# A change to a kernel

A Trainium2 kernel in raw Bass. Each change is traced through the code before it is run; then its result is given, and at the end why.

## The inputs

From the reference program:

~~~python
kernel_name = 'mk_gnn_preln_d4_gnn_r64_3f06eb'
~~~

The reference program's inputs, by name, type and shape:

~~~text
x: float32 [100000, 64]
src: int32 [50000]
dst: int32 [50000]
L0_gnn_W1: float32 [64, 64]
L0_gnn_b1: float32 [64]
L0_gnn_W2: float32 [64, 64]
L0_gnn_b2: float32 [64]
L0_gnn_Wg: float32 [64, 128]
L0_gnn_bg: float32 [64]
L1_gnn_W1: float32 [64, 64]
L1_gnn_b1: float32 [64]
L1_gnn_W2: float32 [64, 64]
L1_gnn_b2: float32 [64]
L2_gnn_Wq: float32 [64, 64]
L2_gnn_Wk: float32 [64, 64]
L2_gnn_Wv: float32 [64, 64]
L3_gnn_W: float32 [64, 64]
L3_gnn_b: float32 [64]
L3_gnn_gamma: float32 [64]
L3_gnn_beta: float32 [64]
~~~

## The kernel

This version passes the check below. Parts that the changes do not touch are left out, as marked.

~~~python
from contextlib import ExitStack
import concourse.bass as bass
from concourse import mybir
ALU = mybir.AluOpType
ACT = mybir.ActivationFunctionType
AX_X = mybir.AxisListType.X
F32 = mybir.dt.float32
BF16 = mybir.dt.bfloat16
I32 = mybir.dt.int32
P = 128
D = 64
HEADS = 4
DH = D // HEADS
GB = 8
N_NODES = 100000
N_EDGES = 50000
NG = -(-N_NODES // (P * GB))
NG += -NG % 4
NROW = NG * P * GB
NBLK = NG * GB
U = 4
NT = -(-N_EDGES // P)
NT += -NT % U
NIT = NT // U
PAD_KEY = 1 << 20
PAY = D + HEADS
W2 = GB * D
HB = GB // 2
RB = 8
AHEAD = 3
BACK = 3
TP = NT // 4
S4 = 4
FULL = (NIT - AHEAD) // S4
(FIRST, CONV_A, CONV_GATE, CONV_B, CONV_RES, ATT_RES, ROUND_A, ROUND_B, ROUND_C, LAST) = range(10)
CONVS = (CONV_A, CONV_GATE, CONV_B, CONV_RES, ROUND_A, ROUND_B, ROUND_C, LAST)
ROUNDS = (ROUND_A, ROUND_B, ROUND_C, LAST)
READS_X = (FIRST, CONV_GATE, CONV_RES, ATT_RES, LAST)
WRITES_X = (CONV_GATE, CONV_RES, ATT_RES)
LN_RELU = (FIRST, CONV_GATE, CONV_RES, ATT_RES)
LINKS = {FIRST: 6, CONV_A: 2, CONV_GATE: 16, CONV_B: 2, CONV_RES: 9, ATT_RES: 9, ROUND_A: 10, ROUND_B: 10, ROUND_C: 10, LAST: 10}
def gnn_kernel(nc, x, src, dst, dst_row, src_row, wt, bias, out):
    with ExitStack() as ctx:
        def sb(name, shape, dt=F32):
            return ctx.enter_context(nc.sbuf_tensor(name, shape, dt))
        def ps(name, shape, dt=F32):
            return ctx.enter_context(nc.psum_tensor(name, shape, dt))
        def sem(name):
            return ctx.enter_context(nc.semaphore(name))
        table = [nc.dram_tensor(f"table{k}", [NROW, D], F32).ap() for k in range(10)]
        total = [nc.dram_tensor(f"total{k}", [NROW + P, D], F32).ap() for k in range(10)]
        sel_d = nc.dram_tensor("sel_d", [NG, P, 2 * GB * P], BF16).ap()
        payloads = [nc.dram_tensor(f"payload{q}", [NROW + P, PAY], F32).ap() for q in range(U)]
        payload = payloads[0]
        xres = [nc.dram_tensor(f"xres{k}", [NROW, D], F32).ap() for k in range(3)]
# ... lines 56 to 61 left out
        hi = sb("hi", [P, NT])
# ... lines 63 to 68 left out
        dinv = sb("dinv", [P, NBLK])
# ... lines 70 to 76 left out
        xt = sb("xt", [P, S4, W2])
# ... lines 78 to 80 left out
        aT = sb("aT", [P, 2, W2])
        z = sb("z", [P, S4, W2])
        sq = sb("sq", [P, 2, W2])
        xc = sb("xc", [P, S4, W2])
        gate = sb("gate", [P, 2, W2])
        xnew = sb("xnew", [P, S4, W2])
        tnew = sb("tnew", [P, S4, W2])
        mean = sb("mean", [P, S4, GB])
        var = sb("var", [P, S4, GB])
        std = sb("std", [P, S4, GB])
        rstd = sb("rstd", [P, S4, GB])
# ... lines 92 to 133 left out
        pA = [ps(f"pA{u}", [P, 512]) for u in range(2)]
# ... lines 135 to 144 left out
        NAMES = ("row_in pchain c1 c2 oht_ready oht_used flag_ready fast_wt "
# ... lines 146 to 158 left out
        x_in = [sem(f"x_in{u}") for u in range(S4)]
        t0_in = [sem(f"t0_in{u}") for u in range(S4)]
        raw_in = [sem(f"raw_in{u}") for u in range(S4)]
        st_t = [sem(f"st_t{u}") for u in range(S4)]
# ... lines 163 to 168 left out
        def grp(tab, g, w=D):
            return tab[0:NROW, :].rearrange("(g p s) d -> g p (s d)", p=P, s=GB)[bass.ds(g, 1) if not isinstance(g, int) else slice(g, g + 1)].rearrange("g p c -> p (g c)")
        def col(t, g):
            return t[:, bass.ds(g * GB, GB)].unsqueeze(2).to_broadcast([P, GB, D])
        def b3(ap):
            return ap.rearrange("p (s d) -> p s d", s=GB)
        def spread(ap):
            return ap.unsqueeze(2).to_broadcast([P, GB, D])
        def vec(k):
            return bsb[:, k, :].unsqueeze(1).to_broadcast([P, GB, D])
        def before(k, kinds):
            return NG * sum(1 for j in range(k) if j in kinds)
        def n_loads(k):
            return (k in CONVS) + (k in READS_X) + (k == CONV_GATE) + (k == ATT_RES)
        def loads_before(k):
            return 16 * (NG // 2) * sum(n_loads(j) for j in range(k))
        def n_tstores(k):
            return 1 if k in (LAST, CONV_RES) else 2
        def tstores_before(k):
            return 16 * (NG // 2) * sum(n_tstores(j) for j in range(k))
        def xstores_before(k):
            return 16 * (NG // 2) * sum(1 for j in range(k) if j in WRITES_X)
        KINDS = {ev: CONVS for ev in "f_agg f_add f_trans f_evac f_mm f_sel f_idx".split()}
# ... lines 192 to 197 left out
        PER_BATCH = ("f_idx",)
        def upto(ev, k, m):
            return (NIT if ev in PER_BATCH else NG) * sum(1 for j in range(k) if j in KINDS[ev]) + m + 1
        def after(eng, ev, k, m, lag=0):
            if isinstance(m, int) and m < lag:
                return
            eng.wait_ge(s[ev], upto(ev, k, m - lag))
        def landed(eng, sems, kinds, k, m, u, turn, each=1, lag=0):
            if isinstance(m, int) and m < lag:
                return
            eng.wait_ge(sems[u], 16 * (each * (turn - lag // S4 + 1) + NG // S4 * sum(dmas(j, kinds) for j in range(k))))
        def raw_before(k, q):
            return sum(1 for j in range(k) if j in CONVS) * len(range(q, NIT, S4))
        def dmas(j, kinds):
            return kinds.get(j, 0)
        X_LOADS = {k: 1 + U * (k == ATT_RES) for k in READS_X}
        T0_LOADS = {CONV_GATE: 1}
        OWN_LOADS = {k: 1 for k in CONVS}
        T_STORES = {k: 1 for k in range(10)}
        X_STORES = {k: 1 for k in WRITES_X}
        def x_part(k):
            return {CONV_GATE: 5, FIRST: 0, ATT_RES: 0}.get(k, 2)
        def steps(eng, k, body):
            lo = -(-(x_part(k) + 1 + S4) // S4)
            hi = FULL if k in CONVS else NG // S4
            for n in range(lo * S4):
                body(k, n, n % S4, n // S4)
            with eng.Fori(lo, hi) as it:
                for u in range(S4):
                    body(k, it * S4 + u, u, it)
            for n in range(hi * S4, NG + x_part(k) + 3):
                body(k, n, n % S4, n // S4)
        def at(n, u, it, off):
            m = n - off
            return (not isinstance(m, int)) or 0 <= m < NG, m, (u - off) % S4, it + (u - off) // S4
        ZERO_PAY = U * (NG + 1)
        SCATTERS = 16 * NIT
        def links_before(k):
            return sum(NG * LINKS[j] for j in range(k))
        LEAD = 3
        def edge_steps(eng, body):
            def static(n):
                return lambda off: (0 <= n + off < NT, (n + off) // U, (n + off) % U)
            def dynamic(t, q):
                return lambda off: (True, t + (q + off) // U, (q + off) % U)
            for n in range(-IDX_LEAD, U):
                body(static(n))
            with eng.Fori(1, NIT - 1) as t:
                for q in range(U):
                    body(dynamic(t, q))
            for n in range(NT - U, NT + 2):
                body(static(n))
        IDX_LEAD = LEAD
        def slot_scattered(eng, q, t, a=0):
            if not (isinstance(t, int) and t == 0 and a == 0):
                eng.wait_ge(scattered[q], SCATTERS * a + 16 * t)
        BIAS = {CONV_A: 0, CONV_GATE: 1, CONV_B: 2, CONV_RES: 3, ROUND_A: 4, ROUND_B: 4, ROUND_C: 4, LAST: 4}
        B_GATE, B_GAMMA, B_BETA = 5, 6, 7
        pG = pB[1]
        def y_bank(k, q):
            return pB[0] if k == CONV_GATE else pB[q % 2]
        @block.sync
        def _(sp):
# ... lines 261 to 276 left out
            def load(k, g, u, base):
                if k in CONVS:
                    sp.wait_ge(s["trans_done"], before(k, CONVS) + base * 2 + u + 1)
                    sp.dma_start(own[:, u, :], grp(total[k - 1], g)).then_inc(loaded[u], 16)
                if k in READS_X or k == CONV_GATE or k == ATT_RES:
                    sp.wait_ge(s["t_ready"], NG * k + base * 2 + u + 1)
                if k in READS_X:
                    a = x if k in (FIRST, CONV_GATE) else xres[WRITES_X.index(k) - 1 if k != LAST else 2]
                    sp.dma_start(xt[:, u, :], grp(a, g)).then_inc(loaded[u], 16)
                if k == CONV_GATE:
                    sp.dma_start(t0[:, u, :], grp(table[FIRST], g)).then_inc(loaded[u], 16)
                if k == ATT_RES:
                    sp.dma_start(pay_in[:, u, :], grp(payload, g)).then_inc(loaded[u], 16)
            def store(k, g, u, base):
                if k in WRITES_X:
                    sp.wait_ge(s["x_ready"], before(k, WRITES_X) + base * 2 + u + 1)
                    sp.dma_start(grp(xres[WRITES_X.index(k)], g), xnew[:, u, :]).then_inc(stored_x[u], 16)
                sp.wait_ge(s["t_ready"], NG * k + base * 2 + u + 3)
                if k == LAST:
                    sp.dma_start(grp(out, g), tnew[:, u, :]).then_inc(stored_t[u], 16)
                else:
                    sp.dma_start(grp(table[k], g), tnew[:, u, :]).then_inc(stored_t[u], 16)
                    if n_tstores(k) == 2:
                        sp.dma_start(grp(total[k], g), tnew[:, u, :]).then_inc(stored_t[u], 16)
            def edge_rows(k, t, a):
                rows = src_row if k == CONV_RES else dst_row
                for q in range(U):
                    sp.wait_ge(s["idx_ready"], NT * a + t * U + q + 1)
                    sp.dma_start(krow[:, q, :], rows[bass.ds(t * U + q, 1), :].rearrange("a e -> (a e)").partition_broadcast(P)).then_inc(krow_in[q], 16)
            sp.dma_start(rowlay, dst_row.rearrange("(c p) e -> p c e", p=TP)).then_inc(s["row_in"], 16)
            for j in range(2):
                for h in range(2):
                    sp.dma_start(wgp[h * D:(h + 1) * D, j, h * D:(h + 1) * D], wt[(5 + j) * D:(6 + j) * D, :]).then_inc(s["row_in"], 16)
            with sp.Fori(0, NG // 2) as h:
                for u in range(2):
                    sp.wait_ge(s["sel_made"], h * 2 + u + 1)
                    sp.dma_start(sel_d[bass.ds(h * 2 + u, 1)].rearrange("a p c -> p (a c)"), sel[:, u].rearrange("p k n -> p (k n)")).then_inc(sel_out[u], 16)
            for u in range(2):
                sp.wait_ge(sel_out[u], 16 * (NG // 2))
            def fast(k, n, u, it):
                if k in CONVS:
                    live, m, q, turn = at(n, u, it, 0)
                    if live:
                        after(sp, "f_sel", k, m, S4)
                        sp.dma_start(sel[:, q].rearrange("p k n -> p (k n)"), sel_d[m:m + 1].rearrange("a p c -> p (a c)") if isinstance(m, int) else sel_d[bass.ds(m, 1)].rearrange("a p c -> p (a c)")).then_inc(sel_in[q], 16)
                        after(sp, "f_add", k, m, S4)
                        sp.dma_start(own[:, q, :], grp(table[k - 1], m)).then_inc(own_in[q], 16)
                if k == CONV_GATE:
                    live, m, q, turn = at(n, u, it, 0)
                    if live:
                        after(sp, "f_cat", k, m, S4)
                        sp.dma_start(t0[:, q, :], grp(table[FIRST], m)).then_inc(t0_in[q], 16)
                if k in READS_X:
                    live, m, q, turn = at(n, u, it, max(0, x_part(k) - 2))
                    if live:
                        after(sp, "f_out" if k == LAST else "f_x" if k in WRITES_X else "f_sqin", k, m, S4)
                        a = x if k in (FIRST, CONV_GATE) else xres[WRITES_X.index(k) - 1 if k != LAST else 2]
                        sp.dma_start(xt[:, q, :], grp(a, m)).then_inc(x_in[q], 16)
                        if k == ATT_RES:
                            sp.dma_start(pay_in[:, q, :], grp(payload, m)).then_inc(x_in[q], 16)
                            after(sp, "f_pay", k, m, 2)
                            for j in range(1, U):
                                sp.dma_start(pay_more[:, j - 1, q % 2, :], grp(payloads[j], m)).then_inc(x_in[q], 16)
                live, m, q, turn = at(n, u, it, x_part(k) + 2)
                if live:
                    if k in WRITES_X:
                        after(sp, "f_x", k, m)
                        sp.dma_start(grp(xres[WRITES_X.index(k)], m), xnew[:, q, :]).then_inc(st_x[q], 16)
                    after(sp, "f_out", k, m)
                    sp.dma_start(grp(out if k == LAST else table[k], m), tnew[:, q, :]).then_inc(st_t[q], 16)
            def pass_stored(eng, sems, kinds, k):
                for q in range(S4):
                    eng.wait_ge(sems[q], 16 * (NG // S4) * sum(dmas(j, kinds) for j in range(k + 1)))
            sp.wait_ge(s["flag_ready"], 1)
            even = sp.value_load(flag[0:1, 0:1], min_val=0, max_val=1)
            with sp.If(even == 1):
                for k in range(10):
                    steps(sp, k, fast)
                    pass_stored(sp, st_t, T_STORES, k)
                    if k in WRITES_X:
                        pass_stored(sp, st_x, X_STORES, k)
                    if k == CONV_RES:
                        with sp.Fori(0, NIT) as t:
                            edge_rows(k, t, 0)
                        for q in range(U):
# ... lines 362 to 385 left out
        def _(pool):
# ... lines 387 to 395 left out
            def gather(k, a, n, q, t):
                pool.wait_ge(s["idx_ready"], NT * a + U * t + q + 1 + U)
                pool.wait_ge(s["sum_done"], NT * a + U * t + q + 1)
                pool.sem_inc(s["go"], 1)
                if k == CONV_RES:
                    pool.indirect_dma_start(msg[:, q, 0:D], None, table[k], bass.IndirectOffsetOnAxis(ap=idx_g[:, q, 0:1], axis=0)).then_inc(gathered[q], 16)
                    pool.indirect_dma_start(msg[:, q, D:2 * D], None, table[k], bass.IndirectOffsetOnAxis(ap=idx_g[:, q, 1:2], axis=0)).then_inc(gathered[q], 16)
                else:
                    pool.indirect_dma_start(msg[:, q, 0:D], None, table[k], bass.IndirectOffsetOnAxis(ap=idx_g[:, q, 0:1], axis=0)).then_inc(gathered[q], 16)
            def scatter(k, a, q, t, apart=False):
                pool.wait_ge(s["sum_used"], NT * a + U * t + q + 1 + U)
                if apart:
                    slot_scattered(pool, q, t, a)
                elif q:
                    pool.wait_ge(scattered[q - 1], SCATTERS * a + 16 * t + 16)
                else:
                    pool.wait_ge(scattered[U - 1], SCATTERS * a + 16 * t)
                w = PAY if k == CONV_RES else D
                pool.sem_inc(s["go"], 1)
                pool.indirect_dma_start(payloads[q if apart else 0] if k == CONV_RES else total[k], bass.IndirectOffsetOnAxis(ap=idx_s[:, q:q + 1], axis=0),
                                        summed[:, q, 0:w], None, compute_op=ALU.add).then_inc(scattered[q], 16)
# ... lines 417 to 420 left out
            def edge_pass(k, a):
                for q in range(LEAD):
                    gather(k, a, q, q, 0)
                with pool.Fori(0, NIT - 1) as t:
                    for q in range(U):
                        gather(k, a, None, (q + LEAD) % U, t + (q + LEAD) // U)
                        scatter(k, a, q, t)
                for q in range(U):
                    if q + LEAD < U:
                        gather(k, a, None, q + LEAD, NIT - 1)
                    scatter(k, a, q, NIT - 1)
            def fast_gather(k, b, slot):
                q = slot % S4
                after(pool, "f_agg", k, b, RB - BACK)
                if isinstance(b, int) and S4 <= b < RB - BACK:
                    pool.wait_ge(raw_in[q], 16 * U * (b // S4 + raw_before(k, q)))
                pool.sem_inc(s["go"], 1)
                nc.gpsimd.tensor_copy(idx_f[:, q, :], row["src"][:, bass.ds(b * U, U)]).then_inc(s["f_idx"], 1)
                after(pool, "f_idx", k, b)
                pool.sem_inc(s["go"], 1)
                for j in range(U):
                    pool.indirect_dma_start(ring[:, slot * U + j, :], None, table[k - 1], bass.IndirectOffsetOnAxis(ap=idx_f[:, q, j:j + 1], axis=0)).then_inc(raw_in[q], 16)
            def add_payloads(k, m, q, turn):
                landed(pool, x_in, X_LOADS, k, m, q, turn, each=X_LOADS[k])
                pool.sem_inc(s["go"], 1)
                for j in range(U - 1):
                    ins = nc.gpsimd.tensor_tensor(pay_in[:, q, :], pay_in[:, q, :], pay_more[:, j, q % 2, :], ALU.add)
                    if j < U - 2:
                        ins.then_inc(s["chp"], 1)
                        pool.wait_ge(s["chp"], m * (U - 2) + j + 1)
                        pool.sem_inc(s["go"], 1)
                ins.then_inc(s["f_pay"], 1)
            def fast_edge(tile):
                live, t, q = tile(LEAD)
                if live:
                    gather(CONV_RES, 0, None, q, t)
                live, t, q = tile(-1)
                if live:
                    scatter(CONV_RES, 0, q, t, apart=True)
# ... lines 460 to 462 left out
            with pool.If(even == 1):
                for k in range(10):
                    if k in CONVS:
                        for q in range(S4):
                            pool.wait_ge(st_t[q], 16 * (NG // S4) * k)
                        for b in range(RB):
                            fast_gather(k, b, b)
# ... lines 470 to 474 left out
                    if k == CONV_RES:
                        for q in range(S4):
                            pool.wait_ge(st_t[q], 16 * (NG // S4) * (k + 1))
                        pool.wait_ge(s["zero_pay"], 16 * ZERO_PAY)
                        edge_steps(pool, fast_edge)
# ... lines 480 to 491 left out
        def _(act):
# ... lines 493 to 498 left out
            act.wait_ge(s["deg_done"], 1)
            nc.scalar.activation(root[:, 0:NBLK // 2], pA[0][:, 0:NBLK // 2], ACT.Sqrt, bias=1.0).then_inc(s["root_done"], 1)
            nc.scalar.activation(root[:, NBLK // 2:NBLK], pA[1][:, 0:NBLK // 2], ACT.Sqrt, bias=1.0).then_inc(s["root_done"], 1)
            def step(k, h, u):
                n = h * 2 + u
                if k in CONVS:
                    c = before(k, CONVS)
                    act.wait_ge(s["trans_done"], c + n + 3)
                    act.wait_ge(s["y_ready"], c + n - 1 + 2)
                    nc.scalar.copy(aT[:, u, :], pA[u][:]).then_inc(s["aT_ready"], 1)
                if k == CONV_GATE:
                    act.wait_ge(s["catT_psum"], n + 1)
                    act.wait_ge(s["g_ready"], n + 1)
                    nc.scalar.copy(catT[:, u, 0:HB, :].rearrange("p a b -> p (a b)"), pC[0][:]).then_inc(s["catT_ready"], 1)
                    nc.scalar.copy(catT[:, u, HB:GB, :].rearrange("p a b -> p (a b)"), pC[1][:]).then_inc(s["catT_ready"], 1)
                    act.wait_ge(s["gate_ready"], n * 2 + 1)
                    nc.scalar.activation(gate[:, u, :], gate[:, u, :], ACT.Sigmoid).then_inc(s["gate_ready"], 1)
                if k in LN_RELU or k in ROUNDS:
                    c = before(k, LN_RELU + ROUNDS)
                    act.wait_ge(s["sq_ready"], 2 * (c + n) + 1)
                    nc.scalar.activation(sq[:, u, :], xc[:, u, :], ACT.Square).then_inc(s["std_ready"], 1)
                    act.wait_ge(s["sq_ready"], 2 * (c + n) + 2)
                    nc.scalar.activation(std[:, u, :], var[:, u, :], ACT.Sqrt).then_inc(s["std_ready"], 1)
            def edge_q(t, q):
                m = U * t + q
                act.wait_ge(s["hT_done"], m + 1)
                act.wait_ge(s["qkv_done"], m + 1)
                nc.scalar.copy(msgT[:, q, :], pB[q % 2][:, 0:P]).then_inc(s["hT_ready"], 1)
                act.wait_ge(s["qkv_done"], m + 1 + U)
                nc.scalar.copy(qs[:, q, :], pC[q % 2][:, 0:D]).then_inc(s["q_ready"], 1)
            def edge_exp(t, q):
                act.wait_ge(s["att_ready"], U * t + q + 1)
                nc.scalar.activation(pay[:, q, D:PAY], attc[:, q, :], ACT.Exp).then_inc(s["exp_ready"], 1)
            def edge_sums(k, a, t, q):
                act.wait_ge(s["sum_done"], NT * a + U * t + q + 1 + U)
                slot_scattered(act, q, t, a)
                w = PAY if k == CONV_RES else D
                nc.scalar.copy(summed[:, q, 0:w], pA[q % 2][:, 0:w]).then_inc(s["sum_used"], 1)
            def edge(k, a, t):
                for q in range(U):
                    if k == CONV_RES:
                        edge_q(t, q)
                        edge_exp(t, q)
                    edge_sums(k, a, t, q)
            def fast_edge(tile):
                live, t, q = tile(1)
                if live:
                    edge_q(t, q)
                live, t, q = tile(0)
                if live:
                    edge_exp(t, q)
                live, t, q = tile(-1)
                if live:
                    edge_sums(CONV_RES, 0, t, q)
            def fast_select(k, n, u, it):
                live, m, q, turn = at(n, u, it, -1)
                if live and k in CONVS:
                    landed(act, sel_in, OWN_LOADS, k, m, q, turn)
                    after(act, "f_agg", k, m, 2)
                    nc.scalar.copy(sel32[:, q % 2].rearrange("p k n -> p (k n)"), sel[:, q].rearrange("p k n -> p (k n)")).then_inc(s["f_sel"], 1)
            def fast(k, n, u, it):
                r = x_part(k) + 1
                live, m, q, turn = at(n, u, it, r)
                if live and k in LN_RELU + ROUNDS:
                    after(act, "f_var", k, m)
                    nc.scalar.activation(std[:, q, :], var[:, q, :], ACT.Sqrt).then_inc(s["f_std"], 1)
                fast_select(k, n, u, it)
                if k == CONV_GATE:
                    live, m, q, turn = at(n, u, it, 3)
                    if live:
                        after(act, "f_gtr", k, m)
                        after(act, "f_gmm", k, m, 1)
                        nc.scalar.copy(hhT[:, 0:HB, :].rearrange("p a b -> p (a b)"), pD[0][:])
                        nc.scalar.copy(hhT[:, HB:GB, :].rearrange("p a b -> p (a b)"), pD[1][:]).then_inc(s["f_gev"], 1)
                    live, m, q, turn = at(n, u, it, 4)
                    if live:
                        after(act, "f_gin", k, m)
                        nc.scalar.activation(gate[:, q % 2, :], gate[:, q % 2, :], ACT.Sigmoid).then_inc(s["f_gate"], 1)
                live, m, q, turn = at(n, u, it, r)
                if live and k in KINDS["f_pre"]:
                    after(act, "f_pre", k, m)
                    landed(act, st_t, T_STORES, k, m, q, turn, lag=S4)
                    for j in range(GB):
                        ins = nc.scalar.mul(tnew[:, q, j * D:(j + 1) * D], xc[:, q, j * D:(j + 1) * D], dinv[:, bass.ds(m * GB + j, 1)])
                    ins.then_inc(s["f_out"], 1)
                live, m, q, turn = at(n, u, it, 1)
                if live and k in CONVS:
                    after(act, "f_trans", k, m)
                    after(act, "f_mm", k, m, 2)
                    nc.scalar.copy(aT[:, q % 2, :], pA[q % 2][:]).then_inc(s["f_evac"], 1)
                live, m, q, turn = at(n, u, it, x_part(k))
                if live and k in LN_RELU + ROUNDS:
                    after(act, "f_z" if k in ROUNDS else "f_sqin", k, m)
                    after(act, "f_var", k, m, 2)
                    nc.scalar.activation(sq[:, q % 2, :], (z if k in ROUNDS else xc)[:, q, :], ACT.Square).then_inc(s["f_sq"], 1)
            act.sem_inc(s["sum_used"], U)
            act.wait_ge(s["flag_ready"], 1)
            even = act.value_load(flag[0:1, 0:1], min_val=0, max_val=1)
            with act.If(even == 1):
                for k in range(10):
                    if k in CONVS:
                        fast_select(k, -1, -1, 0)
                    steps(act, k, fast)
                    if k == CONV_RES:
                        edge_steps(act, fast_edge)
            with act.Else():
              for k in range(10):
                with act.Fori(0, NG // 2) as h:
                    for u in range(2):
                        step(k, h, u)
                if k != LAST:
                    with act.Fori(0, NIT) as t:
                        edge(k, k, t)
        @block.vector
        def _(dve):
            links = [0]
            def link(ins, name="dchain"):
                links[0] += 1
                ins.then_inc(s[name], 1)
                dve.wait_ge(s[name], links[0])
            nc.vector.memset(zeros[:], 0.0)
            nc.vector.memset(wqkv[:], 0.0)
            nc.vector.memset(wround[:], 0.0)
# ... lines 622 to 640 left out
            def onehots(t):
                for q in range(U):
                    n = t * U + q
                    dve.wait_ge(s["oh_used"], n + 1)
                    nc.vector.tensor_scalar(onehot_lo[:, q, :], iota_b[:, 0:P], lo[:, bass.ds(n, 1)], None, ALU.is_equal).then_inc(s["oh_ready"], 1)
                    nc.vector.tensor_scalar(onehot_hi[:, q, :], iota_b[:], hi[:, bass.ds(n, 1)], None, ALU.is_equal).then_inc(s["oh_ready"], 1)
            with dve.Fori(0, NIT) as t:
                onehots(t)
# ... lines 649 to 715 left out
            dve.wait_ge(s["root_done"], 2)
            nc.vector.reciprocal(dinv[:], root[:]).then_inc(s["norm_done"], 1)
            dve.wait_ge(s["norm_done"], 1)
            def step(k, h, u):
# ... lines 720 to 723 left out
                def link(ins):
                    made[0] += 1
                    ins.then_inc(s["chain"], 1)
                    dve.wait_ge(s["chain"], base + made[0])
# ... lines 728 to 730 left out
                if k in CONVS:
                    dve.wait_ge(s["y_ready"], before(k, CONVS) + n + 1 + 2)
                    ins = nc.vector.tensor_tensor(zt, b3(pB[u][:]), col(dinv, g), ALU.mult)
                    link(ins)
# ... lines 735 to 737 left out
                def out_free():
                    dve.wait_ge(stored_t[u], tstores_before(k) + 16 * n_tstores(k) * h)
                def x_free():
                    dve.wait_ge(stored_x[u], xstores_before(k) + 16 * h)
                if k in (CONV_A, CONV_B):
                    out_free()
                    nc.vector.scalar_tensor_tensor(b3(tnew[:, u, :]), zt, 0.0, col(dinv, g), ALU.max, ALU.mult).then_inc(s["t_ready"], 1)
                if k == CONV_GATE:
                    h0 = cat[:, u, :, 1, :]
                    hh = cat[:, u, :, 0, :]
                    link(nc.vector.tensor_tensor(h0, b3(t0[:, u, :]), col(root, g), ALU.mult))
                    nc.vector.scalar_tensor_tensor(hh, zt, 0.0, h0, ALU.max, ALU.add).then_inc(s["cat_ready"], 1)
                    dve.wait_ge(s["g_ready"], n + 1 + 1)
                    nc.vector.tensor_tensor(b3(gate[:, u, :]), b3(pD[u][:]), vec(B_GATE), ALU.add).then_inc(s["gate_ready"], 1)
                    dve.wait_ge(s["gate_ready"], n * 2 + 2)
                    link(nc.vector.tensor_tensor(zt, hh, b3(gate[:, u, :]), ALU.mult))
# ... lines 754 to 772 left out
                if k in LN_RELU or k in ROUNDS:
# ... lines 774 to 776 left out
                    link(nc.vector.tensor_scalar(m, m, 1.0 / D, None, ALU.mult))
                    nc.vector.tensor_tensor(xct, ln, spread(m), ALU.subtract).then_inc(s["sq_ready"], 1)
                    dve.wait_ge(s["std_ready"], 2 * c + 1)
                    link(nc.vector.tensor_reduce(v, b3(sq[:, u, :]), AX_X, ALU.add))
# ... lines 781 to 783 left out
                if k in LN_RELU:
                    if k != CONV_RES:
                        link(nc.vector.tensor_tensor(r, r, dinv[:, bass.ds(g * GB, GB)], ALU.mult))
                    out_free()
                    nc.vector.scalar_tensor_tensor(b3(tnew[:, u, :]), xct, 0.0, spread(r), ALU.max, ALU.mult).then_inc(s["t_ready"], 1)
                if k in ROUNDS:
                    link(nc.vector.tensor_tensor(xct, xct, spread(r), ALU.mult))
# ... lines 791 to 793 left out
                    last = col(dinv, g) if k != LAST else x_in
                    nc.vector.tensor_tensor(b3(tnew[:, u, :]), xct, last, ALU.mult if k != LAST else ALU.add).then_inc(s["t_ready"], 1)
                while made[0] < LINKS[k]:
                    made[0] += 1
# ... lines 798 to 818 left out
            def target(a, t, q):
                slot_scattered(dve, q, t, a)
                nc.vector.tensor_scalar(idx_s[:, q:q + 1], pos[:, q:q + 1], spare[:, 0:1], None, ALU.add)
            def edge_weights(t, q):
                n = U * t + q
                dve.wait_ge(s["q_ready"], n + 1)
                nc.vector.tensor_tensor(qk[:, q, :], qs[:, q, :], pC[q % 2][:, D:2 * D], ALU.mult).then_inc(s["achain"], 1)
                dve.wait_ge(s["achain"], 2 * n + 1)
                nc.vector.tensor_reduce(att[:, q, :], qk[:, q, :].rearrange("p (h d) -> p h d", h=HEADS), AX_X, ALU.add).then_inc(s["achain"], 1)
                dve.wait_ge(s["achain"], 2 * n + 2)
                nc.vector.tensor_scalar(attc[:, q, :], att[:, q, :], -10.0, 10.0, ALU.max, ALU.min).then_inc(s["att_ready"], 1)
                dve.wait_ge(s["exp_ready"], n + 1)
                nc.vector.tensor_tensor(pay[:, q, 0:D].rearrange("p (h d) -> p h d", h=HEADS),
                                        pC[q % 2][:, 2 * D:3 * D].rearrange("p (h d) -> p h d", h=HEADS),
                                        pay[:, q, D:PAY].unsqueeze(2).to_broadcast([P, HEADS, DH]), ALU.mult).then_inc(s["pay_ready"], 1)
            def edge(k, a, t):
                for q in range(U):
                    edge_index(k, a, t, q)
                    if k == CONV_RES:
                        edge_weights(t, q)
            def fast_edge(tile):
                live, t, q = tile(IDX_LEAD)
                if live:
                    edge_index(CONV_RES, 0, t, q, late=True)
                live, t, q = tile(0)
                if live:
                    target(0, t, q)
                    edge_weights(t, q)
            dve.sem_inc(s["idx_ready"], U)
            dve.sem_inc(s["t_ready"], 2)
            dve.wait_ge(s["mask"], 4)
            def linker(name, k, m, per):
                made = [0]
                start = CHAINS[name](k) + m * per
                def link(ins):
                    made[0] += 1
                    assert made[0] <= per
                    ins.then_inc(s[name], 1)
                    dve.wait_ge(s[name], start + made[0])
                return link
            Z_LINKS = {CONV_A: 2, CONV_B: 2, CONV_GATE: 3, CONV_RES: 2, ATT_RES: 3, ROUND_A: 1, ROUND_B: 1, ROUND_C: 1, LAST: 1}
            X_LINKS = {k: 3 if k == CONV_GATE else 2 for k in LN_RELU}
            N_LINKS = {k: 2 for k in LN_RELU} | {CONV_RES: 1} | {k: 3 for k in ROUNDS} | {LAST: 4}
            CHAINS = {"chz": lambda k: NG * sum(Z_LINKS.get(j, 0) for j in range(k)),
                      "chx": lambda k: NG * sum(X_LINKS.get(j, 0) for j in range(k)),
                      "chr": lambda k: NG * sum(1 for j in range(k) if j in LN_RELU + ROUNDS),
                      "chn": lambda k: NG * sum(N_LINKS.get(j, 0) for j in range(k))}
            def fast(k, n, u, it):
                live, m, q, turn = at(n, u, it, x_part(k) + 1)
                if live and k in LN_RELU + ROUNDS:
                    link = linker("chr", k, m, 1)
                    after(dve, "f_sq", k, m)
                    after(dve, "f_std", k, m, S4)
                    link(nc.vector.tensor_reduce(var[:, q, :], b3(sq[:, q % 2, :]), AX_X, ALU.add))
                    nc.vector.tensor_scalar(var[:, q, :], var[:, q, :], 1.0 / D, 1e-5, ALU.mult, ALU.add).then_inc(s["f_var"], 1)
                live, m, q, turn = at(n, u, it, 0)
                if live and k in CONVS:
                    after(dve, "f_agg", k, m)
                    after(dve, "f_trans", k, m, 2)
                    landed(dve, own_in, OWN_LOADS, k, m, q, turn)
                    nc.vector.tensor_tensor(asum[:, q % 2, :], pC[q % 2][:], own[:, q, :], ALU.add).then_inc(s["f_add"], 1)
                live, m, q, turn = at(n, u, it, x_part(k) + 1)
                if live and k in LN_RELU + ROUNDS:
                    link = linker("chn", k, m, N_LINKS[k])
                    r = rstd[:, q, :]
                    after(dve, "f_std", k, m)
                    link(nc.vector.reciprocal(r, std[:, q, :]))
                    if k in LN_RELU:
                        if k != CONV_RES:
                            link(nc.vector.tensor_tensor(r, r, dinv[:, bass.ds(m * GB, GB)], ALU.mult))
                        landed(dve, st_t, T_STORES, k, m, q, turn, lag=S4)
                        nc.vector.scalar_tensor_tensor(b3(tnew[:, q, :]), b3(xc[:, q, :]), 0.0, spread(r), ALU.max, ALU.mult).then_inc(s["f_out"], 1)
                    else:
                        if k != LAST:
                            after(dve, "f_out", k, m, S4)
                        link(nc.vector.tensor_tensor(b3(xc[:, q, :]), b3(z[:, q, :]), spread(r), ALU.mult))
                        link(nc.vector.tensor_tensor(b3(xc[:, q, :]), b3(xc[:, q, :]), vec(B_GAMMA), ALU.mult))
                        ins = nc.vector.tensor_tensor(b3(xc[:, q, :]), b3(xc[:, q, :]), vec(B_BETA), ALU.add)
                        if k == LAST:
                            link(ins)
                            landed(dve, x_in, X_LOADS, k, m, q, turn)
                            landed(dve, st_t, T_STORES, k, m, q, turn, lag=S4)
                            nc.vector.tensor_tensor(tnew[:, q, :], xc[:, q, :], xt[:, q, :], ALU.add).then_inc(s["f_out"], 1)
                        else:
                            ins.then_inc(s["f_pre"], 1)
                live, m, q, turn = at(n, u, it, 2)
                if live and k in CONVS:
                    link = linker("chz", k, m, Z_LINKS[k])
                    zt = b3(z[:, q, :])
                    after(dve, "f_mm", k, m)
                    if k in ROUNDS:
                        after(dve, "f_sq", k, m, S4)
                    link(nc.vector.tensor_tensor(zt, b3(y_bank(k, q)[:]), col(dinv, m), ALU.mult))
                    if k in ROUNDS:
                        nc.vector.tensor_tensor(zt, zt, bcent[:].unsqueeze(1).to_broadcast([P, GB, D]), ALU.add).then_inc(s["f_z"], 1)
                    else:
                        link(nc.vector.tensor_tensor(zt, zt, vec(BIAS[k]), ALU.add))
                    if k in (CONV_A, CONV_B):
                        landed(dve, st_t, T_STORES, k, m, q, turn, lag=S4)
                        nc.vector.scalar_tensor_tensor(b3(tnew[:, q, :]), zt, 0.0, col(dinv, m), ALU.max, ALU.mult).then_inc(s["f_out"], 1)
                    if k == CONV_GATE:
                        landed(dve, t0_in, T0_LOADS, k, m, q, turn)
                        after(dve, "f_gtr", k, m, S4)
                        link(nc.vector.tensor_tensor(b3(h0[:, q, :]), b3(t0[:, q, :]), col(root, m), ALU.mult))
                        nc.vector.scalar_tensor_tensor(hh[:, q, :], z[:, q, :], 0.0, h0[:, q, :], ALU.max, ALU.add).then_inc(s["f_cat"], 1)
                if k == CONV_GATE:
                    live, m, q, turn = at(n, u, it, 4)
                    if live:
                        after(dve, "f_gmm", k, m)
                        nc.vector.tensor_tensor(b3(gate[:, q % 2, :]), b3(pG[:]), vec(B_GATE), ALU.add).then_inc(s["f_gin"], 1)
                live, m, q, turn = at(n, u, it, x_part(k))
                if live and k in LN_RELU:
                    link = linker("chx", k, m, X_LINKS[k])
                    landed(dve, x_in, X_LOADS, k, m, q, turn, each=X_LOADS[k])
                    if k in WRITES_X:
                        landed(dve, st_x, X_STORES, k, m, q, turn, lag=S4)
                    if k == CONV_GATE:
                        after(dve, "f_gate", k, m)
                        link(nc.vector.tensor_tensor(hh[:, q, :], hh[:, q, :], gate[:, q % 2, :], ALU.mult))
                        nc.vector.tensor_tensor(xnew[:, q, :], hh[:, q, :], xt[:, q, :], ALU.add).then_inc(s["f_x"], 1)
                    if k == CONV_RES:
                        nc.vector.scalar_tensor_tensor(xnew[:, q, :], z[:, q, :], 0.0, xt[:, q, :], ALU.max, ALU.add).then_inc(s["f_x"], 1)
                    if k == ATT_RES:
                        lz = linker("chz", k, m, Z_LINKS[k])
                        after(dve, "f_pay", k, m)
                        pin = pay_in[:, q, :].rearrange("p (s c) -> p s c", s=GB)
                        lz(nc.vector.tensor_scalar(rden[:, q, :, :], pin[:, :, D:PAY], 1e-8, None, ALU.add))
                        lz(nc.vector.reciprocal(rden[:, q, :, :], rden[:, q, :, :]))
                        for hd in range(HEADS):
                            ins = nc.vector.tensor_tensor(b3(z[:, q, :])[:, :, hd * DH:(hd + 1) * DH], pin[:, :, hd * DH:(hd + 1) * DH],
                                                          rden[:, q, :, hd:hd + 1].to_broadcast([P, GB, DH]), ALU.mult)
                        lz(ins)
                        nc.vector.tensor_tensor(xnew[:, q, :], z[:, q, :], xt[:, q, :], ALU.add).then_inc(s["f_x"], 1)
                    if k in WRITES_X:
                        after(dve, "f_x", k, m)
                    xn = b3((xt if k == FIRST else xnew)[:, q, :])
                    link(nc.vector.tensor_reduce(mean[:, q, :], xn, AX_X, ALU.add))
                    link(nc.vector.tensor_scalar(mean[:, q, :], mean[:, q, :], 1.0 / D, None, ALU.mult))
                    after(dve, "f_out", k, m, S4)
                    nc.vector.tensor_tensor(b3(xc[:, q, :]), xn, spread(mean[:, q, :]), ALU.subtract).then_inc(s["f_sqin"], 1)
            dve.wait_ge(s["flag_ready"], 1)
            even = dve.value_load(flag[0:1, 0:1], min_val=0, max_val=1)
            with dve.If(even == 1):
                for k in range(10):
                    steps(dve, k, fast)
                    if k == CONV_RES:
                        edge_steps(dve, fast_edge)
            with dve.Else():
              for k in range(10):
                with dve.Fori(0, NG // 2) as h:
                    for u in range(2):
                        step(k, h, u)
                if k != LAST:
                    with dve.Fori(0, NIT) as t:
                        edge(k, k, t)
        @block.tensor
        def _(pe):
            pe.sem_inc(s["trans_done"], 2)
            pe.sem_inc(s["y_ready"], 2)
            pe.sem_inc(s["g_ready"], 1)
            pe.sem_inc(s["sum_done"], U)
            pe.sem_inc(s["qkv_done"], U)
            pe.sem_inc(s["oh_used"], U)
            def count(t, start=False, stop=False):
                for q in range(U):
                    n = t * U + q
                    pe.wait_ge(s["oh_ready"], 2 * n + 2)
                    for hf in range(2):
                        ins = nc.tensor.matmul(pA[hf][:, 0:NBLK // 2], onehot_lo[:, q, :], onehot_hi[:, q, hf * NBLK // 2:(hf + 1) * NBLK // 2],
                                               start=start and q == 0, stop=stop and q == U - 1, skip_group_check=True)
                    ins.then_inc(s["oh_used"], 1)
                if stop:
                    pe.wait_ge(s["oh_used"], NT + U)
                    pe.sem_inc(s["deg_done"], 1)
# ... lines 993 to 1022 left out
            def edge_products(a, t, q):
                m = U * t + q
                nc.tensor.transpose(pB[q % 2][:, 0:P], msg[:, q, :], ident[:]).then_inc(s["hT_done"], 1)
                pe.wait_ge(s["hT_ready"], m + 1)
                nc.tensor.matmul(pC[q % 2][:, 0:3 * D], msgT[:, q, :], wqkv[:], start=True, stop=True).then_inc(s["qkv_done"], 1)
            def edge_sum(k, a, t, q):
                m = U * t + q
                if k == CONV_RES:
                    pe.wait_ge(s["pay_ready"], m + 1)
                w = PAY if k == CONV_RES else D
                pe.wait_ge(s["sum_used"], NT * a + m + U - 1)
                nc.tensor.matmul(pA[q % 2][:, 0:w], eq[:, q, :], pay[:, q, :] if k == CONV_RES else msg[:, q, 0:D],
                                 start=True, stop=True).then_inc(s["sum_done"], 1)
            def edge(k, a, t):
                for q in range(U):
                    n = NT * a + U * t + q
                    c = 1 if a > CONV_RES else 0
                    pe.wait_ge(gathered[q], 16 * NIT * (a + c) + (t + 1) * (32 if k == CONV_RES else 16))
                    pe.wait_ge(s["idx_ready"], n + 1 + U)
                    if k == CONV_RES:
                        edge_products(a, t, q)
                    edge_sum(k, a, t, q)
            def fast_edge(tile):
                live, t, q = tile(1)
                if live:
                    pe.wait_ge(gathered[q], 32 * (t + 1))
                    edge_products(0, t, q)
                live, t, q = tile(0)
                if live:
                    edge_sum(CONV_RES, 0, t, q)
# ... lines 1053 to 1064 left out
            pe.wait_ge(s["root_done"], 2)
            nc.tensor.matmul(pA[0][:, 0:2], ones[:], checks[:, 0:2], start=True, stop=True).then_inc(s["c2"], 1)
            spots = [pe.alloc_register(f"spot{j}") for j in range(2 * GB)]
            Y_USED = {CONV_A: "f_out", CONV_B: "f_out", CONV_GATE: "f_cat", CONV_RES: "f_x"} | {k: "f_z" for k in ROUNDS}
            columns = ring[:].rearrange("p t c -> p (t c)")
            def fast(k, n, u, it):
# ... lines 1071 to 1089 left out
                if live and k in CONVS:
                    after(pe, "f_add", k, m)
                    after(pe, "f_evac", k, m, 2)
                    for j in range(HB):
                        ins = nc.tensor.transpose(pA[q % 2][:, j * P:(j + 1) * P], asum[:, q % 2, j * P:(j + 1) * P], ident[:])
                    ins.then_inc(s["f_trans"], 1)
                live, m, q, turn = at(n, u, it, 2)
                if live and k in CONVS:
# ... lines 1098 to 1101 left out
                    for j in range(HB):
                        ins = nc.tensor.matmul(y[:, j * P:(j + 1) * P], aT[:, q % 2, j * P:(j + 1) * P], w, start=True, stop=True)
                    ins.then_inc(s["f_mm"], 1)
                if k == CONV_GATE:
                    live, m, q, turn = at(n, u, it, 3)
# ... lines 1107 to 1142 left out
def kernel(**inputs):
# ... lines 1144 to 1164 left out
    args = [nc.dram_tensor(f"in_{n}", v.shape, _mybir.dt.from_np(v.dtype), kind="ExternalInput").ap() for n, v in arrays.items()]
    out = nc.dram_tensor("out_dram", (NROW, D), F32, kind="ExternalOutput").ap()
# ... lines 1167 to 1171 left out
~~~

## The check

Each version is built for the chip and then run in the instruction-level simulator with its race detector on. The run must end, and the outputs must be finite and agree with the reference within bounds. A version can fail by a data race, a semaphore race, a deadlock, NaN or inf, wrong values, a read of memory that it has not written, or a refusal by the build. The simulator fills memory that was never written with NaN and refuses most reads of bytes that still belong to an earlier tile. The race detector takes semaphore waits and drains, with what follows from them, as order. Queue order serves between TensorE's matmuls and transposes, except in the row-tile case below; on another engine it does not order a compute instruction's write after an earlier compute instruction's read, whatever the distance. It also counts as data races, when nothing orders them, two engines on one PSUM bank and 32-partition quadrant, reads included; two matmuls from different row tiles of one tiling mode into one bank and quadrant; and two Pool instructions in which different Q7 cores both read or both write the same 16 partitions, the cores being counted from each operand's start partition. A wait on an engine's compute instruction covers its earlier compute instructions. Most reads of SBUF or PSUM bytes last written under another tensor's name are refused, padding included.

## Change 1, to the kernel above

~~~diff
--- before.py
+++ after.py
@@ -551,7 +551,7 @@
                 if live:
                     edge_sums(CONV_RES, 0, t, q)
             def fast_select(k, n, u, it):
-                live, m, q, turn = at(n, u, it, -1)
+                live, m, q, turn = at(n, u, it, -2)
                 if live and k in CONVS:
                     landed(act, sel_in, OWN_LOADS, k, m, q, turn)
                     after(act, "f_agg", k, m, 2)
@@ -562,6 +562,11 @@
                 if live and k in LN_RELU + ROUNDS:
                     after(act, "f_var", k, m)
                     nc.scalar.activation(std[:, q, :], var[:, q, :], ACT.Sqrt).then_inc(s["f_std"], 1)
+                live, m, q, turn = at(n, u, it, 1)
+                if live and k in CONVS:
+                    after(act, "f_trans", k, m)
+                    after(act, "f_mm", k, m, 2)
+                    nc.scalar.copy(aT[:, q % 2, :], pA[q % 2][:]).then_inc(s["f_evac"], 1)
                 fast_select(k, n, u, it)
                 if k == CONV_GATE:
                     live, m, q, turn = at(n, u, it, 3)
@@ -574,6 +579,11 @@
                     if live:
                         after(act, "f_gin", k, m)
                         nc.scalar.activation(gate[:, q % 2, :], gate[:, q % 2, :], ACT.Sigmoid).then_inc(s["f_gate"], 1)
+                live, m, q, turn = at(n, u, it, x_part(k))
+                if live and k in LN_RELU + ROUNDS:
+                    after(act, "f_z" if k in ROUNDS else "f_sqin", k, m)
+                    after(act, "f_var", k, m, 2)
+                    nc.scalar.activation(sq[:, q % 2, :], (z if k in ROUNDS else xc)[:, q, :], ACT.Square).then_inc(s["f_sq"], 1)
                 live, m, q, turn = at(n, u, it, r)
                 if live and k in KINDS["f_pre"]:
                     after(act, "f_pre", k, m)
@@ -581,23 +591,14 @@
                     for j in range(GB):
                         ins = nc.scalar.mul(tnew[:, q, j * D:(j + 1) * D], xc[:, q, j * D:(j + 1) * D], dinv[:, bass.ds(m * GB + j, 1)])
                     ins.then_inc(s["f_out"], 1)
-                live, m, q, turn = at(n, u, it, 1)
-                if live and k in CONVS:
-                    after(act, "f_trans", k, m)
-                    after(act, "f_mm", k, m, 2)
-                    nc.scalar.copy(aT[:, q % 2, :], pA[q % 2][:]).then_inc(s["f_evac"], 1)
-                live, m, q, turn = at(n, u, it, x_part(k))
-                if live and k in LN_RELU + ROUNDS:
-                    after(act, "f_z" if k in ROUNDS else "f_sqin", k, m)
-                    after(act, "f_var", k, m, 2)
-                    nc.scalar.activation(sq[:, q % 2, :], (z if k in ROUNDS else xc)[:, q, :], ACT.Square).then_inc(s["f_sq"], 1)
             act.sem_inc(s["sum_used"], U)
             act.wait_ge(s["flag_ready"], 1)
             even = act.value_load(flag[0:1, 0:1], min_val=0, max_val=1)
             with act.If(even == 1):
                 for k in range(10):
                     if k in CONVS:
-                        fast_select(k, -1, -1, 0)
+                        for n in (-2, -1):
+                            fast_select(k, n, n, 0)
                     steps(act, k, fast)
                     if k == CONV_RES:
                         edge_steps(act, fast_edge)
@@ -877,30 +878,6 @@
                     after(dve, "f_trans", k, m, 2)
                     landed(dve, own_in, OWN_LOADS, k, m, q, turn)
                     nc.vector.tensor_tensor(asum[:, q % 2, :], pC[q % 2][:], own[:, q, :], ALU.add).then_inc(s["f_add"], 1)
-                live, m, q, turn = at(n, u, it, x_part(k) + 1)
-                if live and k in LN_RELU + ROUNDS:
-                    link = linker("chn", k, m, N_LINKS[k])
-                    r = rstd[:, q, :]
-                    after(dve, "f_std", k, m)
-                    link(nc.vector.reciprocal(r, std[:, q, :]))
-                    if k in LN_RELU:
-                        if k != CONV_RES:
-                            link(nc.vector.tensor_tensor(r, r, dinv[:, bass.ds(m * GB, GB)], ALU.mult))
-                        landed(dve, st_t, T_STORES, k, m, q, turn, lag=S4)
-                        nc.vector.scalar_tensor_tensor(b3(tnew[:, q, :]), b3(xc[:, q, :]), 0.0, spread(r), ALU.max, ALU.mult).then_inc(s["f_out"], 1)
-                    else:
-                        if k != LAST:
-                            after(dve, "f_out", k, m, S4)
-                        link(nc.vector.tensor_tensor(b3(xc[:, q, :]), b3(z[:, q, :]), spread(r), ALU.mult))
-                        link(nc.vector.tensor_tensor(b3(xc[:, q, :]), b3(xc[:, q, :]), vec(B_GAMMA), ALU.mult))
-                        ins = nc.vector.tensor_tensor(b3(xc[:, q, :]), b3(xc[:, q, :]), vec(B_BETA), ALU.add)
-                        if k == LAST:
-                            link(ins)
-                            landed(dve, x_in, X_LOADS, k, m, q, turn)
-                            landed(dve, st_t, T_STORES, k, m, q, turn, lag=S4)
-                            nc.vector.tensor_tensor(tnew[:, q, :], xc[:, q, :], xt[:, q, :], ALU.add).then_inc(s["f_out"], 1)
-                        else:
-                            ins.then_inc(s["f_pre"], 1)
                 live, m, q, turn = at(n, u, it, 2)
                 if live and k in CONVS:
                     link = linker("chz", k, m, Z_LINKS[k])
@@ -956,6 +933,30 @@
                     link(nc.vector.tensor_scalar(mean[:, q, :], mean[:, q, :], 1.0 / D, None, ALU.mult))
                     after(dve, "f_out", k, m, S4)
                     nc.vector.tensor_tensor(b3(xc[:, q, :]), xn, spread(mean[:, q, :]), ALU.subtract).then_inc(s["f_sqin"], 1)
+                live, m, q, turn = at(n, u, it, x_part(k) + 1)
+                if live and k in LN_RELU + ROUNDS:
+                    link = linker("chn", k, m, N_LINKS[k])
+                    r = rstd[:, q, :]
+                    after(dve, "f_std", k, m)
+                    link(nc.vector.reciprocal(r, std[:, q, :]))
+                    if k in LN_RELU:
+                        if k != CONV_RES:
+                            link(nc.vector.tensor_tensor(r, r, dinv[:, bass.ds(m * GB, GB)], ALU.mult))
+                        landed(dve, st_t, T_STORES, k, m, q, turn, lag=S4)
+                        nc.vector.scalar_tensor_tensor(b3(tnew[:, q, :]), b3(xc[:, q, :]), 0.0, spread(r), ALU.max, ALU.mult).then_inc(s["f_out"], 1)
+                    else:
+                        if k != LAST:
+                            after(dve, "f_out", k, m, S4)
+                        link(nc.vector.tensor_tensor(b3(xc[:, q, :]), b3(z[:, q, :]), spread(r), ALU.mult))
+                        link(nc.vector.tensor_tensor(b3(xc[:, q, :]), b3(xc[:, q, :]), vec(B_GAMMA), ALU.mult))
+                        ins = nc.vector.tensor_tensor(b3(xc[:, q, :]), b3(xc[:, q, :]), vec(B_BETA), ALU.add)
+                        if k == LAST:
+                            link(ins)
+                            landed(dve, x_in, X_LOADS, k, m, q, turn)
+                            landed(dve, st_t, T_STORES, k, m, q, turn, lag=S4)
+                            nc.vector.tensor_tensor(tnew[:, q, :], xc[:, q, :], xt[:, q, :], ALU.add).then_inc(s["f_out"], 1)
+                        else:
+                            ins.then_inc(s["f_pre"], 1)
             dve.wait_ge(s["flag_ready"], 1)
             even = dve.value_load(flag[0:1, 0:1], min_val=0, max_val=1)
             with dve.If(even == 1):
~~~

### Trace

1. The hunks in order.
 - `fast_select`: offset -1 becomes -2 (`sel_in`, `sel`, `sel32`, `f_sel`).
 - ACT `fast`: the `aT` evacuation (`pA`, `f_evac`) moves ahead of the select.
 - ACT `fast`: the `Square` (`sq`, `f_sq`) moves ahead of the `mul` into `tnew`.
 - The old copies of both blocks are removed.
 - ACT prelude: selects for n = -2 and -1.
 - DVE: the `chn` block (`rstd`, `xc`, `tnew`, `f_out`, `f_pre`) moves from after the add to the end of the step.

2. Constants. NG = 98 + 2 = 100, NT = 392, NIT = 98, FULL = 23. For x_part 2, `lo` = 2, the loop runs it = 2..22, and the tail runs n = 92..104. Does the select index hold? The prelude gives m=0,q=0,turn=0 and m=1,q=1,turn=0. Step 0 gives m=2, the last loop step n=91 gives m=93, and in the tail m=99 falls at n=97. Each m is selected once, so the counts match.

3. Is `sel32[:, q % 2]` overwritten early? The select of m waits `after(act, "f_agg", k, m, 2)`, the release of m-2. For m=0,1 of a new pass that wait is skipped, but `landed(act, sel_in...)` needs a load SP issues after `pass_stored` of the previous pass, which follows that pass's outputs. Closed.

4. Evacuation earlier in ACT. It waits `f_trans` m and `f_mm` m-2 with m = n-1, neither needing this step's select, since f_sel n was made at step n-2. PE `fast` is partly left out. The printed lines give the transpose waits `f_add` m and `f_evac` m-2. No cycle shows here.

5. DVE `chn` block at the end, m = n-x_part-1. Are the slots safe? In the rounds, z slot m%4 is rewritten for m+4 three steps after the `chn` read, and that read ends in `link`, which waits. In the LN passes, the x stage of m waits `f_out` m-4 before `xc` is rewritten, one step before `rstd` m is written. `xc` m was written a step earlier, and its `f_sqin` leads through ACT `f_sq`, which DVE waits before the variance. Slots close. `chn` needs `f_std` m, made first in ACT's step from `f_var` made first in DVE's. Closed.

6. Does the deeper select fit SP's order? ACT at step n waits for sel load n+2. SP issues load m at its own step m (`at(n, u, it, 0)`), after finishing step m-1. SP's step ends with `at(n, u, it, x_part(k) + 2)` and `after(sp, "f_out", k, m)`. With x_part 2, step n+1 waits f_out of n+1-4 = n-3. The question is who makes f_out n-3, and when.

7. Non-round passes. CONV_A and CONV_B make f_out in DVE's offset-2 part, so n-3 is done at step n-1. CONV_RES makes n-3 in `chn` of DVE step n, needing f_std n-3 (ahead of the select in ACT), f_agg n, and f_mm n-2 with f_evac n-2 from ACT step n-1. LAST is alike. CONV_GATE: SP step n+1 waits n-6, made by DVE step n with f_gate n-5 from ACT step n-1. No cycle shows on the printed lines.

8. ROUND_A, k=6. DVE gives only `f_pre`; f_out comes from ACT's `nc.scalar.mul(tnew...)` followed by `ins.then_inc(s["f_out"], 1)`, at offset r = 3, placed after `fast_select`. At n=3 in the static prologue:
 - ACT step 3 does std m=0 and evacuation m=2, then select m=5. It waits `sel_in[1]` for turn 1 of this pass.
 - SP issues sel load 5 at SP step 5. SP step 4 has a live store at offset 4, m=0, and waits f_out of k=6, m=0.
 - f_out m=0 is the `mul` in ACT step 3, behind the select of m=5.

9. Can another increment meet that wait? `sel_in[1]` counts one load per four groups: m=1 is turn 0 and m=5 is turn 1. `landed` asks 16·(1+1) plus the previous passes' total, and only load 5 supplies the last 16. f_out m=0 of k=6 has no other printed producer. Strict queue order on ScalarE, as the Trainium skill states, keeps the `mul` from passing the blocked select.

10. Before the change, the select at step n wanted load n+1, so SP had only to finish step n, which waits f_out n-4, made at ACT step n-1. That slack of one step is exactly what offset -2 uses up.

11. Weighing. Buffers and counts of the moved blocks hold. The cycle ACT select 5 → SP load 5 → SP store 0 → f_out 0 → ACT `mul` 0 occurs on every schedule once ROUND_A starts, provided the `even == 1` branch runs; the flag's calculation is left out. No earlier race was found. The forecast is a hang in the first round pass.

Verdict before the run: it deadlocks (chance of passing: 4 in 100).

### Result

The version deadlocked.

~~~text
DeadlockException: Deadlock detected!
simulate(): machine quiescent with 7 timeline(s) still parked — deadlock:
  Core 0: ACT waits for SP, SP waits for ACT.
  The program has branches, so an instruction said to be still to come may never run.
  Core 0: ACT is stuck at I-9751 (EventSemaphore, just before kernel.py:558): sel_in1 (Sem189) is 1616 and must be >= 1632. SP I-1564 (DMACopy, kernel.py:321) would add 16, but comes 1 instruction after I-1562, where SP is stuck; 18 more instructions would add to it.
  Core 0: SP is stuck at I-1562 (DMACopy, kernel.py:346): f_out (Sem122) is 600 and must be >= 601. ACT I-9763 (Activation, kernel.py:592) would add 1, but comes 10 instructions after I-9751, where ACT is stuck; 79 more instructions would add to it.
  Core 0: PL is stuck at I-5683 (EventSemaphore, just before kernel.py:438): f_agg (Sem110) is 405 and must be >= 406. PE I-34135 (Matmult, kernel.py:1086) would add 1, but comes 32 instructions after I-34055, where PE is stuck; 74 more instructions would add to it.
  Core 0: PE is stuck at I-34055 (EventSemaphore, just before kernel.py:1086): f_sel (Sem109) is 405 and must be >= 406. ACT I-9752 (TensorCopy, kernel.py:558) would add 1, but comes 1 instruction after I-9751, where ACT is stuck; 74 more instructions would add to it.
  Core 0: DVE is stuck at I-16688 (TensorReduce, kernel.py:873): f_sq (Sem117) is 401 and must be >= 402. ACT I-9754 (Activation, kernel.py:586) would add 1, but comes 2 instructions after I-9751, where ACT is stuck; 78 more instructions would add to it.
~~~

## Trying a fix

Step 8 found it: ACT needs `sel_in1` 1632 for load 5, and SP needs `f_out` 601, ROUND_A's first. The repair must put the `mul` of group n-3 ahead of the select of n+2; placing the select last keeps its offset and every moved block.

~~~diff
--- before.py
+++ after.py
@@ -568,5 +568,4 @@
                     after(act, "f_mm", k, m, 2)
                     nc.scalar.copy(aT[:, q % 2, :], pA[q % 2][:]).then_inc(s["f_evac"], 1)
-                fast_select(k, n, u, it)
                 if k == CONV_GATE:
                     live, m, q, turn = at(n, u, it, 3)
@@ -592,4 +591,5 @@
                         ins = nc.scalar.mul(tnew[:, q, j * D:(j + 1) * D], xc[:, q, j * D:(j + 1) * D], dinv[:, bass.ds(m * GB + j, 1)])
                     ins.then_inc(s["f_out"], 1)
+                fast_select(k, n, u, it)
             act.sem_inc(s["sum_used"], U)
             act.wait_ge(s["flag_ready"], 1)
~~~

At ACT step n, `f_out` n-3 now precedes the wait for load n+2, so SP can pass its store in step n+1. Select n+1 still comes at the end of step n-1, ahead of every block of step n. CONV_GATE stores only n-6 there. No count or buffer changes. The remaining risk is the left-out order of PE `fast`, or a race that the deadlock hid. Chance of passing: 87 in 100.

The patched version passed the check.

The run confirms that the cycle is gone and that no race or second hang showed behind it; the patched version was not run on a chip. The patch cures the fault but gives up the select's place ahead of the gate blocks, the `Square` and the `mul` of its step. "The repair must put the `mul` of group n-3 ahead" is too strong: SP could instead issue the `sel` load a step earlier, ahead of the store wait of that step (not tried).

## Why change 1 failed

The deciding rule is in-order issue with semaphore waits: an instruction behind a blocked wait cannot supply what that wait needs. It comes from the code and the message, and the Trainium skill's PSUM page calls ScalarE's queue strict FIFO. Before the change, offset -1 kept the `f_out` that SP needed one ACT step earlier. A chip would hang too when the `even == 1` branch runs (not run).

The trace in hindsight. The forecast was right, and by the real cause. Step 8 decided it, with steps 6 and 10 giving the one-step slack.

Step 11 left the flag open. The result settles that the `even == 1` branch ran, and that the passes before ROUND_A got through, as step 7 held. Step 4 rested partly on PE's left-out lines. The message shows no fault of PE's own, and the patched version passed with those lines and the moved evacuation unchanged.

To carry over. When a stage is made to run further ahead on one queue, count for each pass which step of the loading queue it now needs, and whether any wait ahead of that load, such as a store's, depends on work behind the moved stage. Do this separately where another engine produces the stored result, as ACT does in the rounds.
